# A change to a kernel

A Trainium2 kernel in raw Bass. Each change is traced through the code before it is run; then its result is given, and at the end why.

## The inputs

From the reference program:

~~~python
kernel_name = 'mk_flamingo_gated_d1_seqx_r8_37eb9a'
~~~

The reference program's inputs, by name, type and shape:

~~~text
x: float32 [8, 100, 128]
ctx_512: float32 [8, 1444, 64]
g_xattn: float32 [1]
g_ffn: float32 [1]
L0_xattn_Wq: float32 [128, 1024]
L0_xattn_Wk: float32 [64, 1024]
L0_xattn_Wv: float32 [64, 1024]
L0_xattn_Wo: float32 [1024, 128]
L0_xattn_bo: float32 [128]
L0_ffn_w_gate: float32 [352, 128]
L0_ffn_w_up: float32 [352, 128]
L0_ffn_w_down: float32 [128, 352]
~~~

## The kernel

This version passes the check below. Parts that the changes do not touch are left out, as marked.

~~~python
from contextlib import ExitStack
import concourse.bass as bass
from concourse import mybir
F32 = mybir.dt.float32
F32R = mybir.dt.float32r
I32 = mybir.dt.int32
ALU = mybir.AluOpType
ACT = mybir.ActivationFunctionType
AX = mybir.AxisListType
B, N, D = 8, 100, 128
M, C = 1444, 64
H = 16
INNER = H * C
F = 352
BLOCK = 16
HG = H // 2
ROWS = HG * N
HALF = ROWS // 2
GROUPS = 2 * B
CHUNKS = 12
PFULL = M // CHUNKS
EXTRA = M - PFULL * CHUNKS
CROWS = [PFULL + (c < EXTRA) for c in range(CHUNKS)]
COFF = [sum(CROWS[:c]) for c in range(CHUNKS + 1)]
TILES, TROWS = 7, 116
TSIZE = [min(TROWS, ROWS - t * TROWS) for t in range(TILES)]
MAXC = [0, 482, 964, M]
KC = [0, M // 2, M]
PROBS = 6
SLOTS = 2 * CHUNKS
SCORE_BANKS, RING_BANKS = 2, 4
SUM_V = [0, 3, 9, 10, 11]
SUM_P = [c for c in range(CHUNKS) if c not in SUM_V]
ADDS_V, ADDS_P = len(SUM_V), len(SUM_P) - 1
LAST = GROUPS - 1
LAST_SUM_V, LAST_SUM_P = [0, 3, 4, 5], [1, 2]
HALVED = CHUNKS // 2
LAST_ADDS = [6, 7, 8, 9, 10, 11]
LAST_JOIN_SLOT = 13
assert all(CROWS[c] == CROWS[0] for c in SUM_V[:2] + SUM_P[:2] + LAST_SUM_V[:2] + LAST_SUM_P[:2])
EPS = 1e-5
EXPONENT = 0x7F800000
HALF_BIT = 0x00400000
FT = [128, 128, 96]
WALL = 3 * D + 3 * D + F
LINKS = 9
MAX_SLOTS = [{1: 2, 4: 1, 5: 1, 6: 1, 7: 4, 8: 1, 11: 2, 12: 2, 13: 2, 14: 1, 16: 2, 17: 2}, {1: 1, 3: 2, 6: 1, 7: 4, 8: 1, 9: 1, 10: 2, 13: 1, 14: 2, 15: 4, 17: 1, 18: 1}]
MAX_TILES_SLOT = [19, 18]
SHIFT_SLOT = [20, 20]
FFN_SLOTS = {1: ('zT', 0), 3: ('gate', 0), 4: ('up', 0)}
DOWN_SLOTS = {4: ('hT', 0), 6: ('hT', 1), 8: ('down', 0)}
LAST_FFN_SLOTS = {**FFN_SLOTS, 20: ('hT', 0), 21: ('hT', 1), 22: ('down', 0)}
W_SLOTS = {(2, 4): ('wT', 0), (2, 14): ('wT', 1), (2, 15): ('wT', 2), (2, 16): ('wT', 3), (2, 19): ('wT', 4), (2, 20): ('wT', 5)}
POST_SLOTS = [{7: ('sum', 0), 8: ('proj', 0), 9: ('proj', 1)}, {6: ('sum', 0), 8: ('proj', 0), 9: ('proj', 1)}]
XT_SLOT = 18
LN2_SLOTS = [13, 14]
LN2_APPLY_SLOT = 16
Z_SLOTS = [16, 18, 19, 19, 20, 21, 22, 22, 22]
SIGMOID_SLOTS = [4, 5]
H_SLOTS = [18, 19, 20, 21, 22, 22, 23, 23, 23]
LAST_H_SLOTS = [7, 8, 9, 10, 11, 12, 13, 14, 16]
ADD_LAG, LAST_ADD_SLOT, ADD_LAST_SLOT = 3, 0, 1
PV_SLOTS = [4, 6, 8, 11, 12, 14, 16, 18, 21, 22, 24, 26]
COPY_SLOTS = [2, 3]
Q_SLOT = 0
Q_COPY_SLOTS = [0, 0, 0, 0]
Q_LO_SLOTS = [0, 0]
HEAD_SLOTS = [7, 7, 8, 9, 9, 9, 9, 9]
LN1_SLOTS = [2, 4, 12]
CTX_COPY_SLOTS = [7, 7, 11, 11, 12, 12]
KLO_AT = 7
LAST_ADD_SLOTS = {14: (6, 0), 15: (7, 0), 16: (8, 0), 17: (9, 0), 18: (10, 0), 19: (11, 0), 20: (6, 1), 21: (7, 1), 22: (8, 1), 23: (9, 1)}
LAST_PV_SLOTS = [5, 5, 9, 9, 13, 13, 17, 17, 19, 22, 23, 24]
LAST_POST_SLOTS = {21: ("lsum", 0), 22: ("lproj", 0)}
LAST_COPY_SLOT, LAST_HEADS_SLOT = 20, 23
WARM = [2, 7, 8]
START_WARM = {('max', 0): 2, ('max', 1): 2, ('shift', 0): 0, ('late', 0): 0, ('score', 0): 2}
EARLY, EARLY_TILES = 6, 4
FIRST_SLOTS = {0: [('first', 12), ('first', 13), ('first', 14)], 1: [('first', 15)], 2: [('first', 16), ('first', 17)], 3: [('first', 18), ('first', 19)], 4: [('first', 20)], 5: [('late', 0)], 6: [('q', 0)]}
FIRST_PV_SLOTS = [3, 4, 7, 8, 9, 11, 16, 18, 20, 22, 24, 26]
FIRST_MAX_SLOTS = {8: 3, 9: 2, 10: 3, 12: 2, 13: 1, 14: 2, 15: 2, 18: 5, 19: 1}
FIRST_MAX_TILES_SLOT, FIRST_SHIFT_SLOT = 20, 21
FIRST_Q_SLOT = 6
W_LINK_SLOTS = {(0, 22): 0, (1, 2): 1, (1, 6): 2, (1, 7): 4, (1, 8): 5, (1, 13): 6, (1, 21): 8}
W_POOL_AT = {(1, 4): 3, (1, 6): 7}
POOL_AT = {'ln1': 2, 'ln2': 6, 'swiglu': (1, 2, 4), 'heads': 5}
def ring_keys(g, slot):
    keys = []
    pre = g + 1 < GROUPS
    maxima, shift_slot = (MAX_SLOTS[g % 2], SHIFT_SLOT[g % 2]) if g else (FIRST_MAX_SLOTS, FIRST_SHIFT_SLOT)
    if g == 0:
        keys += FIRST_SLOTS.get(slot, [])
    elif pre and slot == Q_SLOT:
        keys += [("q", 0)]
    ffn = {s: key for (group, s), key in W_SLOTS.items() if group == g} if g < 3 else LAST_FFN_SLOTS if g == GROUPS - 1 else FFN_SLOTS if g % 2 else DOWN_SLOTS if g >= 4 else {}
    if slot in ffn:
        keys += [ffn[slot]]
    if g >= 1 and slot in POST_SLOTS[g % 2]:
        keys += [POST_SLOTS[g % 2][slot]]
    if g == LAST and slot in LAST_POST_SLOTS:
        keys += [LAST_POST_SLOTS[slot]]
    if g % 2 == 0 and g + 2 < GROUPS and slot == XT_SLOT:
        keys += [("xT", 0)]
    if pre and slot in maxima:
        done = sum(n for s, n in maxima.items() if s < slot)
        keys += [("max", u) for u in range(done, done + maxima[slot])]
    if pre and slot == shift_slot:
        keys += [("shift", 0)]
    return keys
FIRST_MAX = [0, 3, 6, 1, 4, 7, 2, 5, 8, 9, 10, 11]
START_VO = {8: 0, 9: 1, 10: 2, 11: 3}
START = [("xT", 0), ("A", 0), ("q", 0)]
for _n, _u in enumerate(FIRST_MAX):
    START += [("vo", START_VO[_n])] if _n in START_VO else []
    START += [("max", _u)]
START += [("shift", 0)]
FINISH = [("sum", 1), ("proj", 1), ("zT", 0), ("gate", 0), ("up", 0), ("hT", 0), ("hT", 1), ("down", 0)]
def number_ring():
    index, n = {}, 0
    for key in START:
        index[(-1, key)] = n
        n += 1
    for g in range(GROUPS):
        for slot in range(SLOTS):
            for key in ring_keys(g, slot):
                index[(g, key)] = n
                n += 1
    for key in FINISH:
        index[(GROUPS, key)] = n
        n += 1
    return index
RING = number_ring()
def cell(g, slot):
    if g == 0 and slot < 2 * EARLY:
        return slot % EARLY, slot // EARLY
    if g == LAST and slot >= 2 * HALVED:
        return HALVED + slot % HALVED, slot // HALVED - 2
    return slot // 2, slot % 2
def scored(g, c, k):
    if g == LAST and c >= HALVED:
        return (1 + k) * HALVED + c + 1
    return (k * EARLY + c if g == 0 and c < EARLY else 2 * c + k) + 1
def pv_order(g):
    blocks = [(j, k) for j in range(CHUNKS // 2) for k in range(2)]
    if g == 0:
        return sorted(blocks[:EARLY], key=lambda block: block[1]) + blocks[EARLY:]
    if g == LAST:
        return blocks[:HALVED] + sorted(blocks[HALVED:], key=lambda block: block[1])
    return blocks
class Turn:
    def __init__(self, g):
        self.g = g
    def count(self, per_group, plus):
        return per_group * self.g + plus
    def batch(self, ahead=0):
        return self.g // 2 + ahead
    def parity(self, ahead=0):
        return (self.g // 2 + ahead) % 2
    def fills(self, ahead=0):
        return (self.g // 2 + ahead) // 2 + 1
    def ring(self, key):
        i = RING[(self.g, key)]
        return i % RING_BANKS, i // RING_BANKS + 1
    def down_batch(self):
        return self.batch(-1 if self.g % 2 or self.g == GROUPS else -2)
    def before(self):
        return Turn(self.g - 1)
def xattn_ffn(nc, x, ctx_in, g_xattn, g_ffn, Wo, bo, w_gate, w_up, w_down, ctxT_in, WqT, WkT, WvT, out):
    with ExitStack() as es:
        def sb(name, shape, dt=F32):
            return es.enter_context(nc.sbuf_tensor(name, shape, dt))
        def sem(name):
            return es.enter_context(nc.semaphore(name))
        scores = es.enter_context(nc.psum_tensor("scores", [128, SCORE_BANKS, 512], F32))
        attn = es.enter_context(nc.psum_tensor("attn", [128, 2, 512], F32))
        ring = es.enter_context(nc.psum_tensor("ring", [128, RING_BANKS, 512], F32))
# ... lines 177 to 191 left out
        a_all = sb("a_all", [128, H, C])
        vo = sb("vo", [128, H, D])
# ... lines 194 to 205 left out
        q_hh = sb("q_hh", [128, 2, ROWS], F32R)
        q_ls = sb("q_ls", [128, 2, TILES * TROWS], F32R)
# ... lines 208 to 218 left out
        xT = sb("xT", [128, 2, N])
# ... lines 220 to 243 left out
        consts_set = sem("consts_set")
        consts_v = sem("consts_v")
        gates_set = sem("gates_set")
        ring_full = [sem(f"ring_full{i}") for i in range(RING_BANKS)]
        ring_free = [sem(f"ring_free{i}") for i in range(RING_BANKS)]
        q_hi_done = sem("q_hi_done")
        k_hi_done = sem("k_hi_done")
        k_first = sem("k_first")
        second_a = sem("second_a")
        second_a_copied = sem("second_a_copied")
        k_second = sem("k_second")
        first_ctx = sem("first_ctx")
        k_ready = sem("k_ready")
# ... lines 257 to 288 left out
        def wait_reads(engine, *uses, own=None):
            last = {}
            for t, key in uses:
                bank, n = t.ring(key)
                if bank != own and (bank not in last or RING[(t.g, key)] > last[bank][0]):
                    last[bank] = (RING[(t.g, key)], n)
            for bank, (_, n) in last.items():
                engine.wait_ge(ring_free[bank], n)
        def chunks_of(g):
            return (LAST_SUM_V, LAST_SUM_P) if g == GROUPS - 1 else (SUM_V, SUM_P)
        def own_adds(t, which):
            own = len(chunks_of(t.g - 1)[which]) - 1
            return t.count((ADDS_V, ADDS_P)[which], own - (ADDS_V, ADDS_P)[which])
        def added(t, c, back=0):
            by_v, by_p = chunks_of(t.g - back)
            own, per, done = (by_v, ADDS_V, sum_v) if c in by_v else (by_p, ADDS_P, sum_p)
            return done, t.count(per, max(own.index(c), 1) - per * back)
        def last_add(c, k):
            done = LAST_ADDS.index(c) if c != "all" else len(LAST_ADDS)
            return Turn(LAST).count(ADDS_V, len(LAST_SUM_V) + len(LAST_ADDS) * k + done)
        def all_groups(engine, group, finish):
            for g in range(GROUPS):
                group(Turn(g))
            finish(Turn(GROUPS))
# ... lines 313 to 338 left out
        def weights_fp4(engine, link):
            if link == 0:
                engine.wait_ge(ffn_in, 80)
            fp4(engine, link, w_raw[:, :], w_fp4[:, :], w_abs[:, :], w_t[:, :], w_small, 128, wq4, 0)
# ... lines 343 to 354 left out
        def _(sp):
            def load_ctx(b, par):
                sp.dma_start(ctx_n[0:PFULL, par, :, :], ctx_in[b, 0:PFULL * CHUNKS, :].rearrange("(p c) d -> p c d", c=CHUNKS)).then_inc(ctx_loaded[par], 16)
                sp.dma_start(ctx_n[PFULL:PFULL + 1, par, 0:EXTRA, :], ctx_in[b, PFULL * CHUNKS:M, :].rearrange("(p c) d -> p c d", c=EXTRA)).then_inc(ctx_loaded[par], 16)
            def load_x(b, par):
                sp.dma_start(x_in[0:N, par, :], x[b, :, :]).then_inc(x_loaded[par], 16)
            load_x(0, 0)
            sp.dma_start(wkT[0:C, 0:4, 0, :], WkT[0:C, 0:4, :]).then_inc(qk_in[0], 16)
            sp.dma_start(ctxT[:, 0:KC[1]], ctxT_in[0, :, 0:KC[1]]).then_inc(first_ctx, 16)
            sp.dma_start(ctxT[:, KC[1]:M], ctxT_in[0, :, KC[1]:M]).then_inc(ctxT_loaded, 16)
            for r in range(2):
                rows = slice(64 * r, 64 * r + C)
                sp.dma_start(wkT[rows, 4:8, r, :], WkT[rows, 4:8, :]).then_inc(qk_in[1], 16)
            sp.dma_start(wqT[:, 4:8, :], WqT[:, 4:8, :]).then_inc(qk_in[1], 16)
            for i in range(2):
                sp.dma_start(wvT[:, :, i, :], WvT).then_inc(wvo_in, 16)
            sp.dma_start(wo[:, :, :], Wo.rearrange("(j p) n -> p j n", p=128)).then_inc(wvo_in, 16)
            sp.dma_start(tanh_x[:, :], g_xattn.partition_broadcast(128)).then_inc(small_in, 16)
            sp.dma_start(tanh_f[:, :], g_ffn.partition_broadcast(128)).then_inc(small_in, 16)
            sp.dma_start(bo_bc[:, :], bo.partition_broadcast(128)).then_inc(small_in, 16)
            load_ctx(0, 0)
            sp.wait_ge(consts_v, 4)
            for i, w in enumerate((w_gate, w_up)):
                at = w_raw[:, i * 3 * D:(i + 1) * 3 * D].rearrange("p (k n) -> p k n", k=3)
                sp.dma_start(at[:, 0:2, :], w[0:256, :].rearrange("(k p) n -> p k n", p=128)).then_inc(ffn_in, 16)
                sp.dma_start(at[0:FT[2], 2, :], w[256:F, :]).then_inc(ffn_in, 16)
            sp.dma_start(w_raw[:, 6 * D:], w_down).then_inc(ffn_in, 16)
            def store(t):
                b = t.down_batch()
                par = b % 2
                wait_reads(sp, (t, ("down", 0)))
                sp.dma_start(out[b, :, :], y_out[0:N, par, :]).then_inc(stored[par], 16)
            def group(t):
                if t.g % 2 == 0 and t.g + 2 < GROUPS:
                    if t.g >= 2:
                        sp.wait_ge(res_done, t.batch())
                        sp.wait_ge(ln1_done, t.batch())
                    load_x(t.batch(1), t.parity(1))
                    sp.wait_ge(k_hi_done, 6 * t.batch(1) - 4)
                    if t.g == 0:
                        sp.wait_ge(first_lo, 2)
                        sp.wait_ge(k_first, 1)
                        sp.wait_ge(k_second, 1)
                    sp.dma_start(ctxT[:, :], ctxT_in[t.batch(1), :, :]).then_inc(ctxT_loaded, 16)
                    if t.g >= 2:
                        sp.wait_ge(pv_done, t.count(12, 0))
                    load_ctx(t.batch(1), t.parity(1))
                if t.g % 2 == 0 and t.g >= 4 or t.g == GROUPS - 1:
                    store(t)
            def finish(t):
                store(t)
                for par in range(2):
                    sp.wait_ge(stored[par], 16 * (B // 2 + 1))
            all_groups(sp, group, finish)
# ... lines 409 to 418 left out
            def rstd_of(stat, which, stats_sem, count, eps_sem, rstd_sem, done):
                pool.wait_ge(stats_sem, count)
                pool.tensor_tensor(stat[0:N, 7:8], stat[0:N, 7:8], eps[0:N, :], ALU.add).then_inc(eps_sem, 1)
                pool.wait_ge(eps_sem, done)
                pool.tensor_tensor(rstd[0:N, which:which + 1], stat[0:N, 7:8], minus_half[0:N, :], ALU.pow).then_inc(rstd_sem, 1)
            def ln2_rows(t):
                rstd_of(stats[:, 1, :], 1, ln2_stats, 2 * t.batch(), ln2_eps, ln2_rstd, t.batch())
                pool.wait_ge(ln2_rstd, t.batch())
                pool.tensor_tensor(offset[0:N, :], stats[0:N, 1, 6:7], rstd[0:N, 1:2], ALU.mult).then_inc(ln2_mean, 1)
                pool.wait_ge(ln2_mean, t.batch())
                pool.tensor_tensor(offset[0:N, :], offset[0:N, :], minus_one[0:N, :], ALU.mult).then_inc(ln2_offset, 1)
# ... lines 430 to 441 left out
            def residual(b, par, fills):
                pool.wait_ge(x_loaded[par], 16 * fills)
                pool.tensor_tensor(x_res[0:N, par, :], x_in[0:N, par, :], bo_bc[0:N, :], ALU.add).then_inc(res_done, 1)
# ... lines 445 to 473 left out
            def split_k(t):
                b = t.batch(1)
                pool.wait_ge(k_hi_done, 6 * b - 2)
                pool.tensor_tensor(scratch[0:1, 0:1], ones[0:1, 0:1], ones[0:1, 0:1], ALU.add).then_inc(k_ready, 1)
                pool.wait_ge(k_ready, b)
                pool.dma_start(k_hl[b % 2][0:C, :], ctxT_in[b, :, :], accum_op=ALU.add).then_inc(k_lo_done, 16)
            def group(t):
                for c in range(CHUNKS):
                    if c == KLO_AT and t.g % 2 == 0 and t.g + 2 < GROUPS:
                        split_k(t)
                    if c == POOL_AT['ln1'] and t.g % 2 == 0 and t.g + 2 < GROUPS:
                        rstd_of(stats[:, 0, :], 0, ln1_stats, 2 * t.batch(2), ln1_eps, ln1_rstd, t.batch(2))
                        residual(t.batch(1), t.parity(1), t.fills(1))
                    if c == POOL_AT['ln2'] and t.g % 2 == 0 and t.g >= 2:
                        ln2_rows(t)
                    if t.g % 2 and t.g >= 3 and c in POOL_AT['swiglu']:
                        swiglu(pool, t, POOL_AT['swiglu'].index(c))
                    if (t.g, c) in W_POOL_AT:
                        weights_fp4(pool, W_POOL_AT[t.g, c])
                    if c == POOL_AT['heads'] and t.g >= 1:
                        for step in range(4):
                            add_heads(t, step)
                    if c in chunks_of(t.g)[1][1:]:
                        add(t, c)
            def finish(t):
                rstd_of(stats[:, 1, :], 1, ln2_stats, 2 * t.batch(), ln2_eps, ln2_rstd, t.batch())
                pool.wait_ge(sigmoid_done, 2 * t.batch() - 1)
                swiglu(pool, t, 1)
            all_groups(pool, group, finish)
        @block.scalar
        def _(act):
            def copy_q(t, step):
                half, r = (t.g + 1) % 2, step // 2
                bank, n = t.ring(("q", 0))
                if step == 0:
                    act.wait_ge(ring_full[bank], n)
                cols, rows = slice(r * HALF, (r + 1) * HALF), slice(64 * (step % 2), 64 * (step % 2) + C)
                act.activation(q_hh[rows, half, cols], ring[64 * r:64 * r + C, bank, 0:HALF], ACT.Copy).then_inc(q_hi_done, 1)
            def copy_k(t, step):
                part, par = step % 2, t.parity(1)
                cols = slice(KC[part], KC[part + 1])
                if step == 0 and t.g < 0:
                    act.wait_ge(first_ctx, 16)
                elif step == 0 or step == 1 and t.g < 0:
                    act.wait_ge(ctxT_loaded, 16 * t.batch(2))
                key = (k_hl[par][0:C, cols], k_h1[par][0:C, cols], k_hl[par][C:128, cols])[step // 2 if t.g >= 0 else 1]
                act.activation(key, ctxT[:, cols], ACT.Copy, scale=-1.0 if t.g >= 0 and step < 2 else 1.0).then_inc(k_hi_done, 1)
            def scale_head(t, h):
                i, k = h % 4, h // 4
                bank, n = t.ring(("proj", k))
                if i == 0:
                    act.wait_ge(ring_full[bank], n)
                if h == 0:
                    wait_reads(act, (t, ("sum", 0)))
# ... lines 528 to 530 left out
                if i == 3:
                    op.then_inc(ring_free[bank], 1)
            def ring_use(t, key):
                kind, k = key
                if kind not in ("vo", "wT", "xT", "zT", "gate", "up", "hT"):
                    return
                bank, n = t.ring(key)
                src, free = ring[:, bank, :], ring_free[bank]
                act.wait_ge(ring_full[bank], n)
                if kind == "vo":
                    view = vo[:, :, :].rearrange("p (j r) n -> p r j n", r=2)
                    act.wait_ge(gates_set, 1)
                    act.activation(view[:, k % 2, 4 * (k // 2):4 * (k // 2) + 4], src.rearrange("p (j n) -> p j n", n=D), ACT.Copy, scale=tanh_x[:, 0:1]).then_inc(free, 1)
                elif kind == "wT":
                    if k == 0:
                        act.activation(gateT[:, :], src[:, 0:F], ACT.Copy).then_inc(free, 1)
                    elif k == 1:
                        act.activation(upT[:, 0:256], src[:, 0:256], ACT.Copy).then_inc(free, 1)
                    elif k == 5:
                        act.activation(upT[:, 256:F], src[:, 256:F], ACT.Copy).then_inc(free, 1)
                    else:
                        rows = FT[k - 2]
                        act.activation(downT[0:rows, k - 2, :], src[0:rows, 0:D], ACT.Copy).then_inc(free, 1)
                elif kind == "xT":
                    par = 0 if t.g < 0 else t.parity(1)
                    act.activation(xT[:, par, :], src[:, 0:N], ACT.Copy).then_inc(free, 1)
                elif kind == "zT":
                    act.activation(zT[:, :], src[:, 0:N], ACT.Copy).then_inc(free, 1)
                elif kind == "gate":
                    if t.g == GROUPS:
                        for half in range(2):
                            cols = slice(half * F // 2, (half + 1) * F // 2)
                            act.activation(e_gate[0:N, cols], src[0:N, cols], ACT.Exp, scale=-1.0).then_inc(last_exp, 1)
                    else:
                        act.activation(e_gate[0:N, :], src[0:N, 0:F], ACT.Exp, scale=-1.0)
                    act.activation(gate[0:N, :], src[0:N, 0:F], ACT.Copy).then_inc(free, 1)
                elif kind == "up":
                    act.activation(up[0:N, :], src[0:N, 0:F], ACT.Copy).then_inc(free, 1)
                elif kind == "hT":
                    if k == 0:
                        act.activation(hT[:, 0:2, :], src[:, 0:2 * N], ACT.Copy).then_inc(free, 1)
                    else:
                        act.activation(hT[0:FT[2], 2, :], src[0:FT[2], 0:N], ACT.Copy).then_inc(free, 1)
            act.dma_start(wqT[:, 0:4, :], WqT[:, 0:4, :]).then_inc(qk_in[0], 16)
            act.dma_start(wkT[C:128, 0:4, 1, :], WkT[C:128, 0:4, :]).then_inc(qk_in[0], 16)
            act.wait_ge(consts_v, 1)
            act.activation(unused[0:1, 1:2], unused[0:1, 1:2], ACT.Exp)
            for key in START:
                if key == ("q", 0):
                    for step in range(2):
                        copy_k(Turn(-1), step)
                    for step in range(2):
                        copy_q(Turn(-1), step)
                    act.activation(k_hl[0][C:128, KC[1]:M], ctxT[:, KC[1]:M], ACT.Copy).then_inc(k_second, 1)
                    for step in range(2, 4):
                        copy_q(Turn(-1), step)
                    act.wait_ge(small_in, 48)
                    act.activation(tanh_x[:, :], tanh_x[:, :], ACT.Tanh).then_inc(gates_set, 1)
                    act.activation(tanh_f[:, :], tanh_f[:, :], ACT.Tanh).then_inc(gates_set, 1)
                    act.wait_ge(second_a, 1)
                    act.activation(a_all[:, HG:H, :], attn[:, 1, :].rearrange("p (h c) -> p h c", c=C), ACT.Copy, scale=float(C) ** -0.5).then_inc(second_a_copied, 1)
                ring_use(Turn(-1), key)
            def copy_attn(t, k):
                act.wait_ge(pv_done, t.count(12, -3 * (1 - k) if t.g == GROUPS else k - 1))
                act.activation(attn_sb[:, k * HALF:(k + 1) * HALF], attn[:, k, 0:HALF], ACT.Copy).then_inc(attn_copied, 1)
            def ln2_apply(t):
                act.wait_ge(ln2_offset, t.batch())
                act.activation(z[0:N, :], y[0:N, t.parity(-1), :], ACT.Identity, bias=offset[0:N, :], scale=rstd[0:N, 1:2]).then_inc(ln2_done, 1)
# ... lines 599 to 610 left out
            def group(t):
                for slot in range(SLOTS):
                    exps(t, slot)
                    if t.g == LAST and slot == LAST_COPY_SLOT:
                        copy_attn(Turn(GROUPS), 0)
                    if t.g >= 1 and slot in COPY_SLOTS:
                        copy_attn(t, COPY_SLOTS.index(slot))
                    for step in [i for i in range(4) if (Q_COPY_SLOTS[i] if t.g else FIRST_Q_SLOT) == slot and t.g + 1 < GROUPS]:
                        copy_q(t, step)
                    for step in [i for i in range(6) if CTX_COPY_SLOTS[i] == slot and t.g % 2 == 0 and t.g + 2 < GROUPS]:
                        copy_k(t, step)
                    for h in [i for i in range(HG) if HEAD_SLOTS[i] == slot and t.g >= 1]:
                        scale_head(t, h)
                    for key in ring_keys(t.g, slot):
                        ring_use(t, key)
                    if t.g % 2 == 0 and t.g >= 2 and slot == LN2_APPLY_SLOT:
                        ln2_apply(t)
            def finish(t):
                copy_attn(t, 1)
                for key in FINISH:
                    ring_use(t, key)
            all_groups(act, group, finish)
        @block.tensor
        def _(pe):
            pe.wait_ge(consts_set, 5)
            def ring_use(t, key):
# ... lines 637 to 642 left out
                if t.g > 0 or n > 1:
                    pe.wait_ge(ring_free[bank], n - 1)
                dst = ring[:, bank, :]
                if kind == "A":
# ... lines 647 to 658 left out
                            mm = pe.transpose(dst[:, i * 128:i * 128 + FT[i]], w_fp4[0:FT[i], (first + i) * D:(first + i + 1) * D], ident[0:FT[i], 0:FT[i]])
                    else:
                        i = k - 2
                        mm = pe.transpose(dst[0:FT[i], 0:D], w_fp4[:, 6 * D + 128 * i:6 * D + 128 * i + FT[i]], ident[:, :])
                elif kind == "q":
                    if t.g % 2:
                        if t.g < 0:
                            wait_reads(pe, (t, ("xT", 0)), (t, ("A", 0)), own=bank)
                        else:
                            wait_reads(pe, (t.before(), ("xT", 0)), own=bank)
                    if t.g == 0:
                        pe.wait_ge(second_a_copied, 1)
                    par = (t.g + 1) // 2 % 2
                    for i in range(HG // 2):
                        h = HG * ((t.g + 1) % 2) + 2 * i
                        mm = pe.matmul(dst[:, i * N:(i + 1) * N], a_all[:, h:h + 2, :].rearrange("p i c -> p (i c)"), xT[:, par, :], start=True, stop=True)
                elif kind == "xT":
                    pe.wait_ge(ln1_done, 1 if t.g < 0 else t.batch(2))
                    mm = pe.transpose(dst[:, 0:N], x_hat[0:N, :], ident[0:N, 0:N])
                elif kind == "max":
                    tile, part = k // 3, k % 3
                    if k in (0, 9):
                        pe.wait_ge(q_hi_done, t.count(4, 6 + 2 * (k > 0)))
                    if t.g % 2 and k == 0:
                        if t.g < 0:
                            pe.wait_ge(first_lo, 1)
                            pe.wait_ge(k_first, 1)
                        else:
                            pe.wait_ge(k_lo_done, 16 * t.batch(1))
                            pe.wait_ge(k_hi_done, 6 * t.batch(2) - 4)
# ... lines 689 to 694 left out
                elif kind in ("shift", "late"):
                    pe.wait_ge(max_done, t.count(1, 3) if kind == "shift" and t.g >= 0 else t.count(1, 2))
                    mm = pe.matmul(dst[C:C + TILES, 0:TROWS], maxes[0:TROWS, :], ident[0:TROWS, 0:TROWS], start=True, stop=True)
                elif kind == "sum":
# ... lines 699 to 704 left out
                elif kind == "proj":
                    pe.wait_ge(attn_copied, t.count(2, k - 1))
                    if k == 0 and t.g == 1:
                        wait_reads(pe, *[(Turn(-1), ("vo", part)) for part in range(4)], own=bank)
                    for i in range(4):
                        h = 4 * k + i
# ... lines 711 to 714 left out
                elif kind in ("gate", "up"):
                    wait_reads(pe, (t, ("zT", 0)), own=bank)
                    mm = pe.matmul(dst[0:N, 0:F], zT[:, :], (gateT if kind == "gate" else upT)[:, :], start=True, stop=True)
                elif kind == "hT":
                    pe.wait_ge(hq4, LINKS * (t.down_batch() + 1) + (t.g == GROUPS and k))
                    for i in (0, 1) if k == 0 else (2,):
                        mm = pe.transpose(dst[0:FT[i], (i % 2) * N:(i % 2 + 1) * N], h_fp4[0:N, 128 * i:128 * i + FT[i]], ident[0:N, 0:N])
                elif kind == "down":
                    wait_reads(pe, (t, ("hT", 0)), (t, ("hT", 1)), own=bank)
                    for i in range(3):
                        mm = pe.matmul(dst[0:N, 0:D], hT[0:FT[i], i, :], downT[0:FT[i], i, :], start=(i == 0), stop=(i == 2))
                mm.then_inc(ring_full[bank], 1)
            def head_products(dst, k):
                pe.wait_ge(qk_in[k], 48)
                if k == 0:
                    pe.wait_ge(consts_v, 3)
                for i in range(4):
                    j = 4 * k + i
                    mm = pe.matmul(dst[:, i * 128:(i + 1) * 128], wqT[:, j, :], wkT[:, j, :, :].rearrange("p r c -> p (r c)"), start=True, stop=True)
                return mm
            def keep_warm(times, dst, n=512):
                for _ in range(times):
                    pe.matmul(dst[:, 0:n], ident[:, :], ones[:, 0:1].to_broadcast([128, n]), start=True, stop=True)
            pe.wait_ge(consts_set, 5)
            keep_warm(WARM[0], attn[:, 0, :])
            for key in START:
                if key == ("max", FIRST_MAX[3]):
                    head_products(attn[:, 1, :], 1).then_inc(second_a, 1)
                keep_warm(START_WARM.get(key, 0), attn[:, 0, :], 256)
                ring_use(Turn(-1), key)
            keep_warm(START_WARM[("score", 0)], attn[:, 0, :], 256)
            def score_slot(t, slot):
                c, k = cell(t.g, slot)
                par, half, r, a = t.parity(), t.g % 2, CROWS[c], COFF[c]
                if t.g > 0 or slot >= SCORE_BANKS:
                    pe.wait_ge(probs_full, t.count(SLOTS, slot + 1 - SCORE_BANKS))
                if slot == 0:
                    wait_reads(pe, *[(t.before(), key) for key in (("q", 0), ("shift", 0))])
                    if t.g == 0:
                        pe.wait_ge(consts_set, 9)
                    if t.g % 2 == 0:
                        pe.wait_ge(k_hi_done, 6 * t.batch(1) - 4)
                if t.g == 0 and slot == EARLY:
                    wait_reads(pe, (t, ("late", 0)))
                cols = slice(k * HALF, (k + 1) * HALF)
                dst = scores[0:r, slot % SCORE_BANKS, 0:HALF]
                pe.matmul(dst, k_hl[par][:, a:a + r], q_hh[:, half, cols], start=True, stop=False)
                pe.matmul(dst, k_h1[par][0:C + TILES, a:a + r], q_ls[0:C + TILES, half, cols], start=False, stop=True).then_inc(scores_full, 1)
            def attn_pair(t, i, back):
                j, k = pv_order(t.g - back)[i]
                par = (t.g - back) // 2 % 2
                if i == 0 and t.g % 2 == 0:
                    pe.wait_ge(ctx_loaded[par], 32 * t.fills())
                pe.wait_ge(probs_full, t.count(SLOTS, max(scored(t.g - back, c, k) for c in (2 * j, 2 * j + 1)) - SLOTS * back))
                if (j, k) == (0, 1) and t.g == 0:
                    pe.wait_ge(second_a_copied, 1)
                if j == 0 and t.g >= 1:
                    pe.wait_ge(attn_copied, t.count(2, k - 1))
                for i in (1, 0):
                    c = 2 * j + i
                    r = CROWS[c]
                    mm = pe.matmul(attn[64 * i:64 * i + C, k, 0:HALF], ctx_n[0:r, par, c, :], probs[0:r, c % PROBS, k * HALF:(k + 1) * HALF],
                                   start=(j == 0), stop=(j == CHUNKS // 2 - 1))
                mm.then_inc(pv_done, 1)
            def pv_slots(g):
                return LAST_PV_SLOTS if g == LAST else PV_SLOTS if g else FIRST_PV_SLOTS
            def group(t):
                for slot in range(SLOTS):
                    score_slot(t, slot)
                    for key in ring_keys(t.g, slot):
                        if t.g == 0:
                            keep_warm(START_WARM.get(key, 0) * (key[0] == "late"), attn[:, 0, :])
                        ring_use(t, key)
                    for i in range(CHUNKS):
                        if pv_slots(t.g - 1)[i] == slot + SLOTS and t.g >= 1:
                            attn_pair(t, i, 1)
                    for i in range(CHUNKS):
                        if pv_slots(t.g)[i] == slot:
                            attn_pair(t, i, 0)
# ... lines 794 to 806 left out
        def _(dve):
# ... lines 808 to 814 left out
            def z_fp4_link(t, link):
                if link == 0:
                    dve.wait_ge(ln2_done, t.batch())
                fp4(dve, link, z[0:N, :], z_fp4[0:N, :], f_abs[0:N, 0:D], f_t[0:N, 0:D], f_small, N, zq4, LINKS * t.batch(-1))
            def h_fp4_link(t, link):
                if link == 0:
                    dve.wait_ge(hid_done, 3 * t.batch())
                fp4(dve, link, hid[0:N, :], h_fp4[0:N, :], f_abs[0:N, :], f_t[0:N, :], f_small, N, hq4, LINKS * t.batch(-1))
            def last_heads(k):
# ... lines 824 to 831 left out
                for i in range(4):
# ... lines 833 to 843 left out
                    else:
                        total = (y[0:N, par, :], head_out[0:N, 0, :])[chain]
                        op = dve.scalar_tensor_tensor(out=total, in0=part, scalar=rsum[0:N, h:h + 1], in1=total, op0=ALU.mult, op1=ALU.add)
                    op.then_inc(ring_free[bank] if i == 3 else last_done[chain], 1)
                if k == 1:
                    dve.wait_ge(last_done[0], 4)
                    wait_reads(dve, at)
                    dve.tensor_tensor(y[0:N, par, :], y[0:N, par, :], head_out[0:N, 0, :], ALU.add).then_inc(head_done, 4)
            def sigmoid(t, half):
                if half == 0 and t.g < GROUPS or half == 1 and t.g == GROUPS:
                    dve.wait_ge(hid_done, 3 * t.batch() - 2)
                cols = slice(half * F // 2, (half + 1) * F // 2)
                dve.reciprocal(e_gate[0:N, cols], e_gate[0:N, cols]).then_inc(sigmoid_done, 1)
            def ln_stats(step, src, stat, done, before):
                if step == 0:
                    dve.bn_stats(stat[0:N, 0:6], src).then_inc(done, 1)
                else:
                    dve.wait_ge(done, before + 1)
                    dve.memset(unused[0:1, 0:1], 0.0)
                    dve.bn_aggr(stat[0:N, 6:8], stat[0:N, 0:6]).then_inc(done, 1)
            def ln_apply(src, dst, stat, which, done):
                dve.tensor_scalar(dst, src, stat[0:N, 6:7], rstd[0:N, which:which + 1], ALU.subtract, ALU.mult).then_inc(done, 1)
            def split_first_k(part):
                cols = slice(KC[part], KC[part + 1])
                dve.wait_ge(k_hi_done, part + 1)
                if part == 0:
                    dve.tensor_copy(k_hl[0][C:128, cols], k_h1[0][0:C, cols]).then_inc(k_first, 1)
                dve.tensor_tensor(k_hl[0][0:C, cols], ctxT[:, cols], k_h1[0][0:C, cols].bitcast(F32), ALU.subtract).then_inc(first_lo, 1)
            def split_q(t, r):
                half, (bank, n) = (t.g + 1) % 2, t.ring(("q", 0))
                rows, cols = slice(64 * r, 64 * r + C), slice(r * HALF, (r + 1) * HALF)
                if r == 0:
                    dve.wait_ge(ring_full[bank], n)
                dve.wait_ge(q_hi_done, t.count(4, 4 + 2 * r + 2))
                op = dve.tensor_tensor(q_ls[0:C, half, cols], ring[rows, bank, 0:HALF], q_hh[rows, half, cols].bitcast(F32), ALU.subtract)
                if r == 1:
                    op.then_inc(ring_free[bank], 1)
            def ring_use(t, key):
                kind, k = key
                if kind not in ("A", "max", "first", "shift", "late", "sum", "lsum", "down"):
                    return
                bank, n = t.ring(key)
                src, free = ring[:, bank, :], ring_free[bank]
                if kind in ("first", "late"):
                    t, kind = t.before(), {"first": "max", "late": "shift"}[kind]
                dve.wait_ge(ring_full[bank], n)
                if kind == "A":
                    dve.tensor_scalar(a_all[:, 0:HG, :], src.rearrange("p (h c) -> p h c", c=C), float(C) ** -0.5, None, ALU.mult).then_inc(free, 1)
                elif kind == "max":
                    tile, part = k // 3, k % 3
                    rows = TSIZE[tile]
                    dve.tensor_reduce(max3[0:rows, tile, part:part + 1], src[0:rows, 0:MAXC[part + 1] - MAXC[part]], AX.X, ALU.max).then_inc(free, 1)
                elif kind == "shift":
                    first, last = (0, TILES) if t.g >= 0 else (EARLY_TILES, TILES) if key[0] == "late" else (0, EARLY_TILES)
                    n, cols = last - first, slice(first * TROWS, last * TROWS)
                    dve.tensor_tensor(q_ls[C:C + TILES, (t.g + 1) % 2, cols].rearrange("p (k n) -> p k n", k=n), shift_mask[C:C + TILES, first:last, :],
                                      src[C:C + TILES, 0:TROWS].rearrange("p (o n) -> p o n", o=1).to_broadcast([TILES, n, TROWS]), ALU.mult).then_inc(free, 1)
                elif kind in ("sum", "lsum"):
                    heads = slice(0, HG) if key == ("sum", 0) else slice(4 * k, 4 * k + 4)
                    dve.reciprocal(rsum[0:N, heads], src[0:N, heads]).then_inc(free, 1)
                elif kind == "down":
                    par = t.down_batch() % 2
                    dve.wait_ge(stored[par], 16 * (t.down_batch() // 2 + 1))
                    dve.scalar_tensor_tensor(out=y_out[0:N, par, :], in0=src[0:N, 0:D], scalar=tanh_f[0:N, :], in1=y[0:N, par, :],
                                             op0=ALU.mult, op1=ALU.add).then_inc(free, 1)
# ... lines 909 to 917 left out
            def add_last(t):
                r, par = CROWS[0], (t.g + 1) % 2
                dve.wait_ge(sum_p, own_adds(t, 1))
                dve.wait_ge(sum_v, own_adds(t, 0))
                dve.tensor_tensor(acc_v[0:r, par, :], acc_v[0:r, par, :], acc_p[0:r, par, :], ALU.add).then_inc(sum_v, 1)
            def add_half(c, k):
                r, cols = CROWS[c], slice(k * HALF, (k + 1) * HALF)
                dve.wait_ge(probs_full, Turn(LAST).count(SLOTS, scored(LAST, c, k)))
                dve.wait_ge(sum_v, last_add(c, k))
                dve.tensor_tensor(acc_v[0:r, LAST % 2, cols], acc_v[0:r, LAST % 2, cols], probs[0:r, c % PROBS, cols], ALU.add).then_inc(sum_v, 1)
            def max_tiles(t, first, last, kind="max"):
                wait_reads(dve, *[(t, (kind, 3 * last - i)) for i in (2, 1)])
                dve.tensor_reduce(maxes[0:TROWS, first:last], max3[0:TROWS, first:last, :], AX.X, ALU.max).then_inc(max_done, 1)
            def ln1(t, step):
                par = t.parity(1)
# ... lines 933 to 939 left out
            def ln2(t, step):
                b = t.batch(-1)
                par = t.parity(-1)
                if step == 0:
                    dve.wait_ge(head_done, t.count(4, 0))
                ln_stats(step, y[0:N, par, :], stats[:, 1, :], ln2_stats, 2 * b)
# ... lines 946 to 948 left out
            dve.wait_ge(ln1_rstd, 1)
            ln_apply(x_in[0:N, 0, :], x_hat[0:N, :], stats[:, 0, :], 0, ln1_done)
            dve.wait_ge(consts_v, 6)
            for key in START:
                if key[0] == "shift":
                    max_tiles(Turn(-1), 0, EARLY_TILES)
                    dve.wait_ge(consts_set, 7)
                if key == ("q", 0):
                    for part in range(2):
                        split_first_k(part)
                if key == ("max", FIRST_MAX[3]):
                    for r in range(2):
                        split_q(Turn(-1), r)
                ring_use(Turn(-1), key)
            dve.wait_ge(gates_set, 2)
            def group(t):
                even = t.g % 2 == 0
                for slot in range(SLOTS):
                    for r in [i for i in range(2) if (Q_LO_SLOTS[i] if t.g else FIRST_Q_SLOT) == slot and t.g + 1 < GROUPS]:
                        split_q(t, r)
                    for key in ring_keys(t.g, slot):
                        if key == ("late", 0):
                            max_tiles(t, EARLY_TILES, TILES, "first")
                        ring_use(t, key)
                    if slot == (MAX_TILES_SLOT[t.g % 2] if t.g else FIRST_MAX_TILES_SLOT) and t.g + 1 < GROUPS:
                        max_tiles(t, 0, TILES)
                    c = (slot - ADD_LAG) // 2
                    if (slot - ADD_LAG) % 2 == 0 and c in chunks_of(t.g)[0][1:]:
                        add(t, c)
                    if t.g >= 1 and slot == LAST_ADD_SLOT:
                        add(t.before(), CHUNKS - 1)
                    if t.g >= 1 and slot == ADD_LAST_SLOT:
                        add_last(t)
                    if t.g == LAST and slot in LAST_ADD_SLOTS:
                        add_half(*LAST_ADD_SLOTS[slot])
                    if t.g == LAST and slot == LAST_JOIN_SLOT:
                        add_last(Turn(GROUPS))
                    if t.g == LAST and slot == LAST_HEADS_SLOT:
                        last_heads(0)
                    if even and t.g + 2 < GROUPS and slot in LN1_SLOTS:
                        ln1(t, LN1_SLOTS.index(slot))
                    if even and t.g >= 2:
                        if slot in LN2_SLOTS:
                            ln2(t, LN2_SLOTS.index(slot))
                        for link in [i for i in range(LINKS) if Z_SLOTS[i] == slot]:
                            z_fp4_link(t, link)
                    if not even and t.g >= 3:
                        if slot in SIGMOID_SLOTS:
                            sigmoid(t, SIGMOID_SLOTS.index(slot))
                        slots = LAST_H_SLOTS if t.g == GROUPS - 1 else H_SLOTS
                        for link in [i for i in range(LINKS) if slots[i] == slot]:
                            h_fp4_link(t, link)
                    if (t.g, slot) in W_LINK_SLOTS:
                        weights_fp4(dve, W_LINK_SLOTS[t.g, slot])
# ... lines 1003 to 1035 left out
_INS = ["x", "ctx_512", "g_xattn", "g_ffn", "L0_xattn_Wo", "L0_xattn_bo", "L0_ffn_w_gate", "L0_ffn_w_up", "L0_ffn_w_down"]
def laid_out(np, inputs):
    keys = np.concatenate([np.arange(c, c + CHUNKS * PFULL, CHUNKS) if c >= EXTRA else np.append(np.arange(c, c + CHUNKS * PFULL, CHUNKS), CHUNKS * PFULL + c)
                           for c in range(CHUNKS)])
    views = {name: inputs[name] for name in _INS}
    views["ctxT"] = inputs["ctx_512"][:, keys, :].transpose(0, 2, 1)
    for name in ("Wq", "Wk", "Wv"):
        w = inputs["L0_xattn_" + name]
        views[name + "T"] = w.T.reshape(HG, 128, w.shape[0]).transpose(1, 0, 2)
    return {name: np.ascontiguousarray(a) for name, a in views.items()}
def kernel(**inputs):
# ... lines 1047 to 1051 left out
    for name, a in laid_out(np, inputs).items():
        arrays[f"in_{name}"] = a
        args.append(nc.dram_tensor(f"in_{name}", a.shape, mybir.dt.from_np(a.dtype), kind="ExternalInput").ap())
    args.append(nc.dram_tensor("out", (B, N, D), F32, kind="ExternalOutput").ap())
# ... lines 1056 to 1059 left out
~~~

## The check

Each version is built for the chip and then run in the instruction-level simulator with its race detector on. The run must end, and the outputs must be finite and agree with the reference within bounds. A version can fail by a data race, a semaphore race, a deadlock, NaN or inf, wrong values, a read of memory that it has not written, or a refusal by the build. The simulator fills memory that was never written with NaN and refuses most reads of bytes that still belong to an earlier tile.

## Change 1, to the kernel above

~~~diff
--- before.py
+++ after.py
@@ -74,7 +74,7 @@
 LAST_POST_SLOTS = {21: ("lsum", 0), 22: ("lproj", 0)}
 LAST_COPY_SLOT, LAST_HEADS_SLOT = 20, 23
 WARM = [2, 7, 8]
-START_WARM = {('max', 0): 2, ('max', 1): 2, ('shift', 0): 0, ('late', 0): 0, ('score', 0): 2}
+START_WARM = {('max', 0): 2, ('max', 1): 0, ('score', 0): 0}
 EARLY, EARLY_TILES = 6, 4
 FIRST_SLOTS = {0: [('first', 12), ('first', 13), ('first', 14)], 1: [('first', 15)], 2: [('first', 16), ('first', 17)], 3: [('first', 18), ('first', 19)], 4: [('first', 20)], 5: [('late', 0)], 6: [('q', 0)]}
 FIRST_PV_SLOTS = [3, 4, 7, 8, 9, 11, 16, 18, 20, 22, 24, 26]
@@ -108,12 +108,12 @@
         keys += [("shift", 0)]
     return keys
 FIRST_MAX = [0, 3, 6, 1, 4, 7, 2, 5, 8, 9, 10, 11]
-START_VO = {8: 0, 9: 1, 10: 2, 11: 3}
-START = [("xT", 0), ("A", 0), ("q", 0)]
+START_VO = {6: 0, 9: 1}
+START = [("xT", 0), ("A", 0)]
 for _n, _u in enumerate(FIRST_MAX):
     START += [("vo", START_VO[_n])] if _n in START_VO else []
     START += [("max", _u)]
-START += [("shift", 0)]
+START += [("vo", 2), ("shift", 0), ("vo", 3)]
 FINISH = [("sum", 1), ("proj", 1), ("zT", 0), ("gate", 0), ("up", 0), ("hT", 0), ("hT", 1), ("down", 0)]
 def number_ring():
     index, n = {}, 0
@@ -247,6 +247,9 @@
         ring_full = [sem(f"ring_full{i}") for i in range(RING_BANKS)]
         ring_free = [sem(f"ring_free{i}") for i in range(RING_BANKS)]
         q_hi_done = sem("q_hi_done")
+        first_q = sem("first_q")
+        first_q_twice = sem("first_q_twice")
+        first_q_read = sem("first_q_read")
         k_hi_done = sem("k_hi_done")
         k_first = sem("k_first")
         second_a = sem("second_a")
@@ -504,11 +507,17 @@
         def _(act):
             def copy_q(t, step):
                 half, r = (t.g + 1) % 2, step // 2
-                bank, n = t.ring(("q", 0))
-                if step == 0:
-                    act.wait_ge(ring_full[bank], n)
+                if t.g < 0:
+                    src = attn[:, 0, :]
+                    if step == 0:
+                        act.wait_ge(first_q, 1)
+                else:
+                    bank, n = t.ring(("q", 0))
+                    src = ring[:, bank, :]
+                    if step == 0:
+                        act.wait_ge(ring_full[bank], n)
                 cols, rows = slice(r * HALF, (r + 1) * HALF), slice(64 * (step % 2), 64 * (step % 2) + C)
-                act.activation(q_hh[rows, half, cols], ring[64 * r:64 * r + C, bank, 0:HALF], ACT.Copy).then_inc(q_hi_done, 1)
+                act.activation(q_hh[rows, half, cols], src[64 * r:64 * r + C, 0:HALF], ACT.Copy).then_inc(q_hi_done, 2 if t.g < 0 and step == 0 else 1)
             def copy_k(t, step):
                 part, par = step % 2, t.parity(1)
                 cols = slice(KC[part], KC[part + 1])
@@ -576,11 +585,10 @@
             act.wait_ge(consts_v, 1)
             act.activation(unused[0:1, 1:2], unused[0:1, 1:2], ACT.Exp)
             for key in START:
-                if key == ("q", 0):
+                if key == ("max", FIRST_MAX[0]):
                     for step in range(2):
                         copy_k(Turn(-1), step)
-                    for step in range(2):
-                        copy_q(Turn(-1), step)
+                    copy_q(Turn(-1), 0)
                     act.activation(k_hl[0][C:128, KC[1]:M], ctxT[:, KC[1]:M], ACT.Copy).then_inc(k_second, 1)
                     for step in range(2, 4):
                         copy_q(Turn(-1), step)
@@ -662,16 +670,10 @@
                         mm = pe.transpose(dst[0:FT[i], 0:D], w_fp4[:, 6 * D + 128 * i:6 * D + 128 * i + FT[i]], ident[:, :])
                 elif kind == "q":
                     if t.g % 2:
-                        if t.g < 0:
-                            wait_reads(pe, (t, ("xT", 0)), (t, ("A", 0)), own=bank)
-                        else:
-                            wait_reads(pe, (t.before(), ("xT", 0)), own=bank)
+                        wait_reads(pe, (t.before(), ("xT", 0)), own=bank)
                     if t.g == 0:
                         pe.wait_ge(second_a_copied, 1)
-                    par = (t.g + 1) // 2 % 2
-                    for i in range(HG // 2):
-                        h = HG * ((t.g + 1) % 2) + 2 * i
-                        mm = pe.matmul(dst[:, i * N:(i + 1) * N], a_all[:, h:h + 2, :].rearrange("p i c -> p (i c)"), xT[:, par, :], start=True, stop=True)
+                    mm = q_products(t, dst)
                 elif kind == "xT":
                     pe.wait_ge(ln1_done, 1 if t.g < 0 else t.batch(2))
                     mm = pe.transpose(dst[:, 0:N], x_hat[0:N, :], ident[0:N, 0:N])
@@ -679,6 +681,8 @@
                     tile, part = k // 3, k % 3
                     if k in (0, 9):
                         pe.wait_ge(q_hi_done, t.count(4, 6 + 2 * (k > 0)))
+                    if t.g < 0 and k == 0:
+                        pe.wait_ge(first_q_twice, 1)
                     if t.g % 2 and k == 0:
                         if t.g < 0:
                             pe.wait_ge(first_lo, 1)
@@ -724,6 +728,12 @@
                     for i in range(3):
                         mm = pe.matmul(dst[0:N, 0:D], hT[0:FT[i], i, :], downT[0:FT[i], i, :], start=(i == 0), stop=(i == 2))
                 mm.then_inc(ring_full[bank], 1)
+            def q_products(t, dst):
+                par = (t.g + 1) // 2 % 2
+                for i in range(HG // 2):
+                    h = HG * ((t.g + 1) % 2) + 2 * i
+                    mm = pe.matmul(dst[:, i * N:(i + 1) * N], a_all[:, h:h + 2, :].rearrange("p i c -> p (i c)"), xT[:, par, :], start=True, stop=True)
+                return mm
             def head_products(dst, k):
                 pe.wait_ge(qk_in[k], 48)
                 if k == 0:
@@ -738,18 +748,21 @@
             pe.wait_ge(consts_set, 5)
             keep_warm(WARM[0], attn[:, 0, :])
             for key in START:
+                if key == ("max", FIRST_MAX[0]):
+                    wait_reads(pe, *[(Turn(-1), used) for used in START[0:2]])
+                    q_products(Turn(-1), attn[:, 0, :]).then_inc(first_q, 1)
                 if key == ("max", FIRST_MAX[3]):
                     head_products(attn[:, 1, :], 1).then_inc(second_a, 1)
-                keep_warm(START_WARM.get(key, 0), attn[:, 0, :], 256)
+                keep_warm(START_WARM.get(key, 0), scores[:, 1, :], 256)
                 ring_use(Turn(-1), key)
-            keep_warm(START_WARM[("score", 0)], attn[:, 0, :], 256)
+            keep_warm(START_WARM[("score", 0)], scores[:, 1, :], 256)
             def score_slot(t, slot):
                 c, k = cell(t.g, slot)
                 par, half, r, a = t.parity(), t.g % 2, CROWS[c], COFF[c]
                 if t.g > 0 or slot >= SCORE_BANKS:
                     pe.wait_ge(probs_full, t.count(SLOTS, slot + 1 - SCORE_BANKS))
                 if slot == 0:
-                    wait_reads(pe, *[(t.before(), key) for key in (("q", 0), ("shift", 0))])
+                    wait_reads(pe, *[(t.before(), key) for key in (("q", 0), ("shift", 0))[t.g == 0:]])
                     if t.g == 0:
                         pe.wait_ge(consts_set, 9)
                     if t.g % 2 == 0:
@@ -766,8 +779,8 @@
                 if i == 0 and t.g % 2 == 0:
                     pe.wait_ge(ctx_loaded[par], 32 * t.fills())
                 pe.wait_ge(probs_full, t.count(SLOTS, max(scored(t.g - back, c, k) for c in (2 * j, 2 * j + 1)) - SLOTS * back))
-                if (j, k) == (0, 1) and t.g == 0:
-                    pe.wait_ge(second_a_copied, 1)
+                if j == 0 and t.g == 0:
+                    pe.wait_ge(*((first_q_read, 1), (second_a_copied, 1))[k])
                 if j == 0 and t.g >= 1:
                     pe.wait_ge(attn_copied, t.count(2, k - 1))
                 for i in (1, 0):
@@ -782,8 +795,6 @@
                 for slot in range(SLOTS):
                     score_slot(t, slot)
                     for key in ring_keys(t.g, slot):
-                        if t.g == 0:
-                            keep_warm(START_WARM.get(key, 0) * (key[0] == "late"), attn[:, 0, :])
                         ring_use(t, key)
                     for i in range(CHUNKS):
                         if pv_slots(t.g - 1)[i] == slot + SLOTS and t.g >= 1:
@@ -870,14 +881,19 @@
                     dve.tensor_copy(k_hl[0][C:128, cols], k_h1[0][0:C, cols]).then_inc(k_first, 1)
                 dve.tensor_tensor(k_hl[0][0:C, cols], ctxT[:, cols], k_h1[0][0:C, cols].bitcast(F32), ALU.subtract).then_inc(first_lo, 1)
             def split_q(t, r):
-                half, (bank, n) = (t.g + 1) % 2, t.ring(("q", 0))
+                half = (t.g + 1) % 2
                 rows, cols = slice(64 * r, 64 * r + C), slice(r * HALF, (r + 1) * HALF)
-                if r == 0:
-                    dve.wait_ge(ring_full[bank], n)
+                if t.g < 0:
+                    src, read = attn[:, 0, :], first_q_read
+                else:
+                    bank, n = t.ring(("q", 0))
+                    src, read = ring[:, bank, :], ring_free[bank]
+                    if r == 0:
+                        dve.wait_ge(ring_full[bank], n)
                 dve.wait_ge(q_hi_done, t.count(4, 4 + 2 * r + 2))
-                op = dve.tensor_tensor(q_ls[0:C, half, cols], ring[rows, bank, 0:HALF], q_hh[rows, half, cols].bitcast(F32), ALU.subtract)
+                op = dve.tensor_tensor(q_ls[0:C, half, cols], src[rows, 0:HALF], q_hh[rows, half, cols].bitcast(F32), ALU.subtract)
                 if r == 1:
-                    op.then_inc(ring_free[bank], 1)
+                    op.then_inc(read, 1)
             def ring_use(t, key):
                 kind, k = key
                 if kind not in ("A", "max", "first", "shift", "late", "sum", "lsum", "down"):
@@ -952,14 +968,15 @@
             for key in START:
                 if key[0] == "shift":
                     max_tiles(Turn(-1), 0, EARLY_TILES)
+                    split_q(Turn(-1), 0)
                     dve.wait_ge(consts_set, 7)
-                if key == ("q", 0):
+                if key == ("max", FIRST_MAX[0]):
                     for part in range(2):
                         split_first_k(part)
-                if key == ("max", FIRST_MAX[3]):
-                    for r in range(2):
-                        split_q(Turn(-1), r)
+                    dve.wait_ge(first_q, 1)
+                    dve.tensor_copy(q_hh[C:128, 0, 0:HALF], attn[0:C, 0, 0:HALF]).then_inc(first_q_twice, 1)
                 ring_use(Turn(-1), key)
+            split_q(Turn(-1), 1)
             dve.wait_ge(gates_set, 2)
             def group(t):
                 even = t.g % 2 == 0
~~~

### Trace

**1. The diff, in order.**
- `START_WARM` loses entries. `START` loses `("q",0)`, and the `vo` keys move. This touches ring numbering, banks and counts.
- New semaphores: `first_q`, `first_q_twice`, `first_q_read`.
- `copy_q` at g=-1 reads `attn[:,0,:]`, and step 0 adds 2 to `q_hi_done`.
- The ACT start block moves to `("max",0)`, and step 1 is dropped.
- The PE `q` branch is simplified, `q_products` is split out, and max 0 also waits for `first_q_twice`.
- PE start: `wait_reads`, then `q_products` into attn bank 0. Warm matmuls now write `scores[:,1,:]`.
- Among the ring uses, `score_slot` 0 at g=0 waits only for shift. `attn_pair` waits for `first_q_read`. The late warm-up is removed.
- `split_q` at g=-1 reads attn bank 0. DVE gains a `tensor_copy` into `q_hh[C:128,0,0:HALF]`. The two `split_q` calls move to before shift and after the START loop.

**2. Ring numbering.** START is now xT 0, A 1, max0 2, max3 3, max6 4, max1 5, max4 6, max7 7, vo0 8, max2 9, max5 10, max8 11, vo1 12, max9 13, max10 14, max11 15, vo2 16, shift 17, vo3 18. Group 0 therefore begins at 19, where it began at 20. Could the shift in banks break a reuse? Use i always follows use i-4 on its bank: PE waits `ring_free[bank] >= n-1`, and each use frees once. The distance does not depend on alignment. At the seam, first12 (19) needs max11, first13 (20) needs vo2, first14 (21) needs shift and first15 (22) needs vo3. All of these are consumed inside the START loops of ACT and DVE. `max_tiles` waits for max10 (bank 2, n=4) and max11 (bank 3, n=4), and only the fourth free of each bank can meet those. This closes.

**3. Deadlock at the start.** PE does xT and A, then waits for free[0]>=1 (ACT) and free[1]>=1 (DVE), issues `q_products` and signals `first_q`. ACT does xT, `copy_k` 0 and 1, waits for `first_q`, then runs step 0 (`q_hi_done` = 2), `k_second`, and steps 2 and 3 (3, 4). It next waits for `small_in` and for `second_a`. PE issues `second_a` before max1, ahead of vo0, so ACT is not needed in between beyond the key copies and `copy_q` step 0. DVE does A, `split_first_k` 0 and 1 on `k_hi_done` 1 and 2, waits for `first_q`, and copies. PE max0 needs `q_hi_done >= 2`, `first_q_twice`, `first_lo` and `k_first`, all of which are produced earlier. No cycle appears in the printed lines. The remaining waits of `max` and `vo` lie partly in left-out `ring_use` lines.

**4. Counts.** After g=-1 `q_hi_done` is 2+1+1 = 4, the old total. max9 waits for -4+8 = 4, `split_q(-1,0)` for 2 and `split_q(-1,1)` for 4. Group 0 waits for 6 and 8. These agree.

**5. Is `q_hh` complete?** At g=-1 `half` is 0. ACT step 0 writes rows 0:64, columns 0:400. DVE writes rows 64:128 of the same columns from `attn[0:C,0,0:HALF]`, which is what step 1 took. Steps 2 and 3 write columns 400:800 on both row halves. Max tiles 0 to 2 use columns 0:348. Tile 3, columns 348:464, begins with k=9, which waits for 4. A VectorE read of PSUM and write to SBUF is legal. This closes.

**6. Does the score of group 0 see `q_ls`?** Among the ring uses, slot 0 waits for shift only. DVE issues `split_q(-1,0)` before shift, and the Trainium skill's "PSUM — Partial Sum Buffer" calls the VectorE queue strict FIFO. Slots 0 to 5 have k=0 and read columns 0:400, which that call and shift tiles 0 to 3 wrote. `split_q(-1,1)` comes later, but k=1 first appears at slot 6, where PE waits for `("late",0)`. DVE does that in slot 5, behind `split_q(-1,1)`. This closes for both halves.

**7. Overwrite of attn bank 0.** The first PV pair is (0,0) in slot 3, and it waits for `first_q_read >= 1`. That comes from `split_q(-1,1)`, itself behind `q_hi_done >= 4`, so all ACT reads and the earlier DVE reads are over. Bank 1 keeps `second_a_copied`. The warm matmuls before max0 write scores bank 1, with no reader yet, and the later score matmul is on PE too. This closes.

**8. Who reads attn bank 0 at the same time?** ACT step 0 is `act.activation(q_hh[rows, half, cols], src[64 * r:64 * r + C, 0:HALF], ...)` with r=0: partitions 0:64, 400 columns, PSUM bank attn 0, released by `act.wait_ge(first_q, 1)`. The DVE copy is `dve.tensor_copy(q_hh[C:128, 0, 0:HALF], attn[0:C, 0, 0:HALF])`: the same partitions, quadrants 0 and 1, the same bank, released by `dve.wait_ge(first_q, 1)`.

Does a line order them? DVE's earlier waits are `k_hi_done` 1 and 2, which ACT posts before step 0, so they do not push DVE past step 0. ACT does not wait for `first_q_twice`; only PE does. DVE does not wait for `q_hi_done` before its copy. Nothing separates the two.

By "PSUM — Partial Sum Buffer" of the Trainium skill, two different engines on one bank and quadrant collide even when both only read, and colliding readers can get wrong data. The old form had no such pair: ACT did steps 0 and 1 itself, and `split_q` r=0 waited for `q_hi_done` 2, after both reads of rows 0:64, although its data needs only step 0. ACT steps 2 and 3 on rows 64:128 beside DVE on rows 0:64 lie in other quadrants.

**9. The later reads.** `split_q(-1,0)` waits for 2, which now means step 0 is over, and ACT then touches only rows 64:128. `split_q(-1,1)` waits for 4. Both are clean, so the conflict is confined to the first copy. Whether it is flagged depends on the detector counting read against read; the bytes themselves are not changed by either party.

**10. Weighing.** Ring counts, data coverage, reuse and progress close on printed lines. The one open fault is the unordered ACT and DVE read of attn bank 0, partitions 0:64, both started by `first_q`. It is met before the first max product and is likely to overlap, because both engines sit waiting for the same increment. The forecast is a PSUM bank conflict. The main doubt is that a check may ignore pairs of reads, in which case the version would pass.

Verdict before the run: it fails with a data race (chance of passing: 46 in 100).

### Result

The version failed with a data race.

~~~text
PsumBankConflict: PSUM bank conflict (core 0): Activation READ(attn) and the earlier DVE READ(attn) both use PSUM bank 2, partitions 0-31, and nothing orders them: the earlier instruction is DVE instruction #15 and engine Activation is only synchronized with DVE instructions through #11.
Prior Instruction I-5945 : DVE TensorCopy wait:S[first_q]>=1 out=[dt.float32r@q_hh_set+102400:[[1600, 64], [1, 400]]] in=[dt.float32@attn_set:[[1024, 64], [1, 400]]]  update:S[first_q_twice]++1
Current Instruction I-785 : ACT Activation out=[dt.float32r@q_hh_set:[[1600, 64], [1, 400]]] in=[dt.float32@attn_set:[[1024, 64], [1, 400]], 0, 1, 0] func=ActivationFunctionType.Copy  update:S[q_hi_done]+=2
~~~

## Trying a fix

Step 8 found this. PSUM bank 2 is `attn[:, 0, :]`. Prior I-5945 is the DVE `tensor_copy` updating `first_q_twice`; current I-785 is ACT step 0, `q_hi_done`+=2. ACT is synchronized only through DVE #11, not #15. DVE must wait for count 2.

~~~diff
--- before.py
+++ after.py
@@ -975,4 +975,5 @@
                         split_first_k(part)
                     dve.wait_ge(first_q, 1)
+                    dve.wait_ge(q_hi_done, 2)
                     dve.tensor_copy(q_hh[C:128, 0, 0:HALF], attn[0:C, 0, 0:HALF]).then_inc(first_q_twice, 1)
                 ring_use(Turn(-1), key)
~~~

Step 0 alone raises `q_hi_done` to 2, so the copy follows ACT's read of partitions 0 to 63. Steps 2 and 3 read 64 to 127, other quadrants. Their increments are ordered after the counted one. ACT reaches step 0 without waiting for the copy, so no cycle forms, and no count changes. The chief risk is a second fault in left-out lines or in the moved ring uses, hidden by this early stop. Chance of passing: 87 in 100.

The patched version passed the check.

The pass confirms that `dve.wait_ge(q_hi_done, 2)` orders the two reads; on a chip the patched version was not run. It cures the fault and gives up the overlap of the DVE copy with ACT step 0. The cause's "DVE must wait for count 2" is too strong: ACT waiting for `first_q_twice` before step 0 would order the pair too. The added wait also makes the kept `first_q` wait redundant.

## Why change 1 failed

The deciding rule is in the message and in the Trainium skill's "PSUM — Partial Sum Buffer": two engines may not touch one bank and quadrant together, reads against reads included. Before the change ACT did both reads of rows 0:64 itself, in queue order, and DVE read them only behind `q_hi_done` at 2.

A chip would be harmed when the reads overlap: the page measured ScalarE-read with VectorE-read as raising `PSUM_COLLISION`, with wrong data for readers.

On a chip. This kernel is not run.

The trace in hindsight. The forecast was right, and step 8 decided it.

Recounting START (shift 17, group 0 from 19), the `q_hi_done` values 2, 3, 4 and the waits 2, 4, 6, 8 confirms steps 2 and 4.

Step 9's doubt, whether the detector counts reads against reads, is settled by the message: it does. Step 3 rested partly on left-out `ring_use` lines. That the reads would likely overlap in time, in step 10, was an estimate; the message shows only that nothing orders them. The patched version keeps the printed ring order and the late `split_q(Turn(-1), 1)`, which supports steps 2, 3 and 6 in the simulator.

To carry over. When accesses to PSUM are divided between two engines, check that a wait orders the two engines on each shared bank and 32-partition quadrant, since two reads collide as well. A semaphore that only the later consumer waits for does not order them.
